# A change to a kernel

A Trainium2 kernel in raw Bass. Each change is traced through the code before it is run; then its result is given, and at the end why.

## The inputs

The reference program's inputs, by name, type and shape:

~~~text
L0_attn_x: float32 [16, 256, 128]
L0_attn_Wq: float32 [128, 128]
L0_attn_Wk: float32 [128, 128]
L0_attn_Wv: float32 [128, 128]
L0_ffn_ln1_w: float32 [128]
L0_ffn_ln1_b: float32 [128]
L0_ffn_ln2_w: float32 [128]
L0_ffn_ln2_b: float32 [128]
L0_ffn_w_qkv: float32 [128, 384]
L0_ffn_b_qkv: float32 [384]
L0_ffn_w_o: float32 [128, 128]
L0_ffn_b_o: float32 [128]
L0_ffn_w_gate: float32 [128, 8]
L0_ffn_w1: float32 [8, 128, 512]
L0_ffn_b1: float32 [8, 512]
L0_ffn_w2: float32 [8, 512, 128]
L0_ffn_b2: float32 [8, 128]
L1_attn_P_q: float32 [16, 128, 64]
L1_attn_P_k: float32 [16, 128, 64]
L1_attn_P_v: float32 [16, 128, 64]
L1_attn_P_o: float32 [16, 128, 64]
L1_ffn_gate_w: float32 [16, 128]
L1_ffn_w1: float32 [16, 128, 256]
L1_ffn_w2: float32 [16, 256, 128]
~~~

## The kernel

This version passes the check below. Parts that the changes do not touch are left out, as marked.

~~~python
from contextlib import ExitStack
import concourse.bass as bass
from concourse import mybir
F32 = mybir.dt.float32
F32R = mybir.dt.float32r
BF16 = mybir.dt.bfloat16
I32 = mybir.dt.int32
U32 = mybir.dt.uint32
ALU = mybir.AluOpType
ACT = mybir.ActivationFunctionType
AX = mybir.AxisListType
ds = bass.ds
P = 128
# ... lines 14 to 18 left out
x_first x_loaded w_loaded p_loaded moe_w_loaded ident_zero ident_ready consts_made zero_ready tables_zeroed dve_step
stats_taken spread_ready root_ready xn_ready yn_ready hb_ready
w_turned w_turned_copied pq_turned pq_copied pk_turned pk_copied a_made a_copied po_turned po_copied b1_turned b1_copied
xt_turned xt_copied qkv_done qk_split v_copied
s_ready s_reduced m_turned m_copied st_ready exp_done pv_done ct_copied ct_turned rec_done o_ready
ot_turned ot_copied wo_done h_added x_added rows_init
rt_turned rt_copied rt_logits rt_kept odds_ready sums_ready sums_kept slots_ready weights_ready
scattered x_in0 x_in1 up_in0 up_in1 down_in0 down_in1 e_turned e_copied e_half e_hidden e_gelu e_out e_added e_stored0 e_stored1
combined base_added
u_ready u_copied s0_ready s1_ready max0_ready max1_ready exp0_done exp1_done diag_masked diag_summed
share_ready v1_ready o1_ready o1_turned o1_copied y_ready y_added out_sent
""".split()
def build(nc, A, out):
    B, S, D = A["L0_attn_x"].shape
    NT = B * S // P
    QT = S // P
    HEADS = 16
    HD = D // HEADS
    GROUPS = 4
    UNITS = 8
    SCALE = 1.0 / float(HD) ** 0.5
    JOBS = 2 * B
    DK = A["L1_attn_P_q"].shape[2]
    DV = A["L1_attn_P_v"].shape[2]
    E0, _, F0 = A["L0_ffn_w1"].shape
    E1, _, F1 = A["L1_ffn_w1"].shape
    TOP = 2
    SLOTS = 256
    STEPS0 = NT * P * TOP // SLOTS + E0
    CAP = int(1.25 * NT * P * TOP / E1)
    CT = CAP // P
# ... lines 50 to 58 stand in the diff
            return into.enter_context(nc.sbuf_tensor(name, shape, dt))
        s = {n: ctx.enter_context(nc.semaphore(n)) for n in SEMAPHORES}
        rows_sent = [ctx.enter_context(nc.semaphore(f"rows_sent{j}")) for j in range(4)]
        m_sent = [ctx.enter_context(nc.semaphore(f"m_sent{j}")) for j in range(4)]
        xs_staged = [ctx.enter_context(nc.semaphore(f"xs_staged{j}")) for j in range(4)]
        x_in, up_in, down_in = ([s[f"{n}{p}"] for p in range(2)] for n in ("x_in", "up_in", "down_in"))
        e_stored = [s["e_stored0"], s["e_stored1"]]
        gathered = [ctx.enter_context(nc.semaphore(f"gathered{k}")) for k in range(8)]
        xg = [nc.dram_tensor("xg0", (ROWS0, D), F32).ap(), nc.dram_tensor("xg1", (ROWS1 + NT * P * TOP, D), F32).ap()]
        yg = [nc.dram_tensor("yg0", (ROWS0, D), F32).ap(), nc.dram_tensor("yg1", (ROWS1, D), F32).ap()]
        X = sb("X", [P, NT, D])
        XN = sb("XN", [P, NT, D])
        YN = sb("YN", [P, NT, D])
        HB = sb("HB", [P, NT, D])
        stats = sb("stats", [P, NT, 6])
        st = sb("st", [P, 6, NT])
        ident = sb("ident", [P, P])
        identb = sb("identb", [P, P], BF16)
        ones = sb("ones", [P, P])
        before = sb("before", [P, P])
        tri0 = sb("tri0", [P, 4, P], BF16)
        tri1 = sb("tri1", [P, 2, 2 * P], BF16)
        wo = sb("wo", [P, D])
        lnw = sb("lnw", [P, 4])
        bqk = sb("bqk", [P, 2])
        bv = sb("bv", [P, D])
        bo = sb("bo", [P, D])
        wqkv = [sb(f"wqkv{a}", [P, 3, D]) for a in range(2)]
        b1T = sb("b1T", [P, E0 * F0 // P])
        b2all = sb("b2all", [P, E0, D])
        wg = [sb("wg0", [P, E0]), sb("wg1", [P, E1])]
        AH = sb("AH", [P, HEADS, D])
        PoT = sb("PoT", [P, HEADS // 2, D])
        Pv = sb("Pv", [P, HEADS * DV])
        xs = [sb(f"xs{a}", [P, QT, D]) for a in range(2)]
        xT = [sb(f"xT{a}", [P, S]) for a in range(2)]
        revi = sb("revi", [P, E1], I32)
        rev = sb("rev", [P, E1])
        stepi = sb("stepi", [P, STEPS0], I32)
        stepf = sb("stepf", [P, STEPS0])
        dumpi = sb("dumpi", [P, NT, TOP], I32)
        dump = sb("dump", [P, NT, TOP])
        capi = sb("capi", [P, E1], I32)
        capb = sb("capb", [P, E1])
        top = sb("top", [P, TOP, NT])
        tj = sb("tj", [P, TOP, NT])
        tw = sb("tw", [P, TOP, NT])
        tmp = sb("tmp", [P, 4, NT])
        slot = sb("slot", [P, TOP, NT])
        slot_to = sb("slot_to", [P, TOP, NT], I32)
        slot_from = sb("slot_from", [P, TOP, NT], I32)
        cnt = sb("cnt", [P, 4, E0])
        cnti = sb("cnti", [P, E0], I32)
        emapf = sb("emapf", [P, STEPS0])
        emap = sb("emap", [P, STEPS0], I32)
        def expert_buffers(into):
            return [dict(x=sb(f"ex{p}", [P, CT, D], F32, into), w1=sb(f"ew1{p}", [P, F0], F32, into),
                         w2=sb(f"ew2{p}", [P, F0 // P, D], F32, into), xT=sb(f"exT{p}", [P, CAP], F32, into),
# ... lines 117 to 123 stand in the diff
        with ExitStack() as early:
            praw = sb("praw", [P, HEADS, DK], F32, early)
            kraw = sb("kraw", [P, HEADS, DK], F32, early)
            oraw = sb("oraw", [P, HEADS, DV], F32, early)
            PqT = sb("PqT", [P, HEADS // 2, D], F32, early)
            PkT = sb("PkT", [P, HEADS // 2, D], F32, early)
        with ExitStack() as routing:
            LG = sb("LG", [P, NT, E1], F32, routing)
            OH = sb("OH", [P, TOP, NT, E1], F32, routing)
            RK = sb("RK", [P, NT, E1], F32, routing)
            TA = sb("TA", [P, NT, E1], F32, routing)
            TB = sb("TB", [P, NT, E1], F32, routing)
            inside = sb("inside", [P, NT, E1], F32, routing)
            total = sb("total", [P, NT, E1], F32, routing)
            rT = [sb(f"rT{p}", [P, 4 * P], F32, routing) for p in range(3)]
        ex = expert_buffers(ctx)
        with ExitStack() as first:
            nat = [sb(f"nat{a}", [P, 4, S], F32R, first) for a in range(2)]
            rows = [sb(f"rows{j}", [P, GROUPS, 2, S], F32R, first) for j in range(4)]
            va = [sb(f"va{j}", [P, QT, HEADS, 32], F32, first) for j in range(4)]
            negm = [sb(f"negm{a}", [P, QT, HEADS], F32, first) for a in range(2)]
            mT = [sb(f"mT{a}", [HEADS, S], F32R, first) for a in range(2)]
            probs = sb("probs", [P, 2, 4, S], F32, first)
            ctxT = sb("ctxT", [P, 4, S], F32, first)
            rec = sb("rec", [P, 2 * HEADS], F32, first)
            o = sb("o", [P, QT, D], F32, first)
            oT = sb("oT", [P, S], F32, first)
        for p in range(2):
            ex[p]["g"] = sb(f"eg{p}", [P, 4, HALF])
        U = [sb(f"U{p}", [P, 4, S]) for p in range(2)]
        EX0 = [sb(f"EX0{p}", [P, 4, P]) for p in range(2)]
        EX1 = [sb(f"EX1{p}", [P, 4, S]) for p in range(2)]
        DG = [sb(f"DG{p}", [P, 2, 4, P]) for p in range(2)]
        nm = [sb(f"nm{p}", [P, 2, 4]) for p in range(2)]
        den = [sb(f"den{p}", [P, QT, HEADS]) for p in range(2)]
        num = [sb(f"num{p}", [P, QT, HEADS]) for p in range(2)]
        share = [sb(f"share{p}", [P, QT, HEADS]) for p in range(2)]
        O1 = sb("O1", [P, HEADS * DV])
        O1T = sb("O1T", [P, HEADS // 2, P])
        ps = ctx.enter_context(nc.psum_tensor("ps", [P, 8, 512], F32))
        ps_s, ps_t, ps_pv, ps_m = ps[:, 0:2, :], ps[:, 2:4, :], ps[:, 4:6, :], ps[:, 6:8, :]
        def flat(ap):
            return ap.rearrange("p a d -> p (a d)")
        block = ctx.enter_context(nc.Block())
        @block.sync
        def _(sp):
            xv = A["L0_attn_x"].rearrange("b (q p) d -> p (b q) d", p=P)
            step = NT // 4
            for i in range(4):
                sp.dma_start(X[:, i * step:(i + 1) * step, :], xv[:, i * step:(i + 1) * step, :]).then_inc(s["x_loaded" if i else "x_first"], 16)
            loads = [(wraw[:, i, :], A[n]) for i, n in enumerate(("L0_attn_Wq", "L0_attn_Wk", "L0_attn_Wv"))]
            loads += [(wqkv[1][:, :, :], A["L0_ffn_w_qkv"].rearrange("d (t e) -> d t e", t=3)), (wo[:, :], A["L0_ffn_w_o"])]
            loads += [(lnw[:, i:i + 1], A[n].rearrange("(d a) -> d a", a=1))
                      for i, n in enumerate(("L0_ffn_ln1_w", "L0_ffn_ln1_b", "L0_ffn_ln2_w", "L0_ffn_ln2_b"))]
            loads += [(bqk[:, t:t + 1], A["L0_ffn_b_qkv"][t * D:(t + 1) * D].rearrange("(e a) -> e a", a=1)) for t in range(2)]
            loads += [(bv[:, :], A["L0_ffn_b_qkv"][2 * D:3 * D].rearrange("(a e) -> a e", a=1).broadcast_to([P, D])),
                      (bo[:, :], A["L0_ffn_b_o"].rearrange("(a e) -> a e", a=1).broadcast_to([P, D])),
                      (b2all[:, :, :], A["L0_ffn_b2"].rearrange("(a e) d -> a e d", a=1).broadcast_to([P, E0, D])),
                      (b1raw[:, :], A["L0_ffn_b1"].rearrange("e (f p) -> (e f) p", p=P)),
                      (wg[0][:, :], A["L0_ffn_w_gate"]), (wg1raw[:, :], A["L1_ffn_gate_w"])]
# ... lines 184 to 194 stand in the diff
                src = (YN, XN)[pas]
                if not isinstance(q, int) or 4 * q + j >= 2:
                    sp.wait_ge(s["xt_turned"], 4 * q + j - 1)
                sp.dma_start(xs[j % 2][:, :, :], src[:, ds(8 * q + 2 * j - 2 * B * pas, 2), :]).then_inc(xs_staged[j], 16)
            def send_rows(q, j):
                q, j = q + j // 4, j % 4
                sp.wait_ge(s["qk_split"], 16 * q + 4 * j + 4)
                for g in range(GROUPS):
                    for role, part, side, m in ((0, 2, 0, 1), (0, 1, 1, 1), (1, 0, 0, 2), (2, 2, 0, 2)):
                        sp.dma_start(rows[j][role:P:4, g, side:side + m, :].bitcast(F32),
                                     nat[j % 2][32 * g:32 * g + 32, part:part + m, :].bitcast(F32)).then_inc(rows_sent[j], 16)
            def send_m(q, j):
                q, j = q + j // 4, j % 4
                sp.wait_ge(s["m_copied"], 4 * q + j + 1)
                for g in range(GROUPS):
                    sp.dma_start(rows[j][31:P:32, g, 0, :].bitcast(F32), mT[j % 2][4 * g:4 * g + 4, :].bitcast(F32)).then_inc(m_sent[j], 16)
            def job(pas, q, j, more=4):
                send_m(q, j + 1)
                if more >= 4:
                    stage(pas, q, j + 4)
                if more >= 3:
                    send_rows(q, j + 3)
            sp.wait_ge(s["yn_ready"], FIRST)
            stage(0, 0, 0)
            stage(0, 0, 1)
            sp.wait_ge(s["rows_init"], 12)
            send_rows(0, 0)
            stage(0, 0, 2)
            send_rows(0, 1)
            stage(0, 0, 3)
# ... lines 225 to 228 left out
            for pas in range(2):
                q0 = half_q * pas
                job(pas, q0, 0)
                with sp.Fori(q0, q0 + half_q - 2) as q:
# ... lines 233 to 239 left out
            sp.wait_ge(s["scattered"], 16 * NT * TOP)
            sp.wait_ge(s["weights_ready"], 1)
            def load_x(i, p):
                sp.dma_start(ex[p]["x"][:, 0:2, :], xg[0][ds(i * SLOTS, SLOTS), :].rearrange("(k p) d -> p k d", p=P)).then_inc(x_in[p], 16)
# ... lines 244 to 274 left out
            with sp.Fori(0, STEPS0 // 2 - 2) as h:
# ... lines 276 to 295 left out
            with sp.Fori(0, BEFORE // 2) as h:
                for p in range(2):
                    stage1(2 * h + p + 2, p)
            sp.wait_ge(s["scattered"], 32 * NT * TOP)
            sp.wait_ge(s["weights_ready"], 2)
            def load_tokens(e, p):
                sp.dma_start(ex[p]["x"][:, :, :], xg[1][ds(e * CAP, CAP), :].rearrange("(k p) d -> p k d", p=P)).then_inc(x_in[p], 16)
# ... lines 303 to 313 left out
            with sp.Fori(0, E1 // 2 - 1) as h:
# ... lines 315 to 324 left out
            with sp.Fori(BEFORE // 2, B // 2 - 1) as h:
# ... lines 326 to 328 left out
            for i in range(4):
                sp.wait_ge(s["combined"], TOP * NT + TOP * step * (i + 1))
# ... lines 331 to 333 left out
        def _(pool):
# ... lines 335 to 341 left out
            pool.memset(zeros[:, :], 0.0).then_inc(s["zero_ready"], 1)
            pool.affine_select(out=before[:, :], in_=before[:, :], compare_op=ALU.is_gt, fill=0.0, base=0,
                               pattern=[[1, P]], channel_multiplier=-1).then_inc(s["consts_made"], 1)
            pool.affine_select(out=tri0[:, :, :], in_=tri0[:, :, :], compare_op=ALU.is_ge, fill=NEVER, base=0,
                               pattern=[[0, 4], [-1, P]], channel_multiplier=1).then_inc(s["consts_made"], 1)
            pool.affine_select(out=tri1[:, :, :], in_=tri1[:, :, :], compare_op=ALU.is_ge, fill=NEVER, base=P,
                               pattern=[[0, 2], [-1, 2 * P]], channel_multiplier=1).then_inc(s["consts_made"], 1)
            pool.memset(ones[:, :], 1.0).then_inc(s["consts_made"], 1)
            pool.iota(revi[:, :], pattern=[[-1, E1]], base=E1, channel_multiplier=0).then_inc(s["consts_made"], 1)
            pool.iota(stepi[:, :], pattern=[[1, STEPS0]], base=0, channel_multiplier=0).then_inc(s["consts_made"], 1)
            pool.iota(dumpi[:, :, :], pattern=[[P * TOP, NT], [1, TOP]], base=ROWS1, channel_multiplier=TOP).then_inc(s["consts_made"], 1)
            pool.iota(capi[:, :], pattern=[[CAP, E1]], base=0, channel_multiplier=0).then_inc(s["consts_made"], 1)
            for j in range(4):
                pool.memset(rows[j][:, :, 0, :].bitcast(F32), 0.0).then_inc(s["rows_init"], 1)
                pool.memset(rows[j][:, :, 1, :].bitcast(F32), 1.0).then_inc(s["rows_init"], 1)
                pool.memset(va[j][:, :, :, :], 0.0).then_inc(s["ident_zero"], 1)
                pool.wait_ge(s["ident_zero"], 5 + j)
                pool.memset(va[j][:, :, :, HD:HD + 1], 1.0).then_inc(s["rows_init"], 1)
            def scatter(l, rows_of, n):
                t, k = n // TOP, n % TOP
                pool.indirect_dma_start(
                    out=xg[l], out_offset=bass.IndirectOffsetOnAxis(ap=slot_to[:, k, t:t + 1].bitcast(U32), axis=0),
                    in_=rows_of[:, t, :], in_offset=None).then_inc(s["scattered"], 16)
            def gather(l, n):
                t, k = n // TOP, n % TOP
                if n >= 8:
                    pool.wait_ge(s["combined"], TOP * NT * l + n - 7)
                pool.indirect_dma_start(
                    out=got[n % 8][:, :], out_offset=None, in_=yg[l],
                    in_offset=bass.IndirectOffsetOnAxis(ap=slot_from[:, k, t:t + 1].bitcast(U32), axis=0)).then_inc(gathered[n % 8], 16)
# ... lines 372 to 380 stand in the diff
            for p in range(2):
                pool.wait_ge(e_stored[p], 16 * (STEPS0 // 2))
            for n in range(TOP * NT):
                gather(0, n)
            def diagonal(n, p):
                pool.wait_ge(s["exp0_done"], n + 1)
                if not (isinstance(n, int) and n < 2):
                    pool.wait_ge(s["diag_summed"], n - 1)
                eye = ident[:, :].unsqueeze(1).broadcast_to([P, 4, P])
                pool.tensor_tensor(DG[p][:, 0], EX0[p][:, :, :], eye, ALU.mult).then_inc(s["diag_masked"], 1)
                pool.wait_ge(s["exp1_done"], n + 1)
                pool.tensor_tensor(DG[p][:, 1], EX1[p][:, :, P:2 * P], eye, ALU.mult).then_inc(s["diag_masked"], 1)
            for n in range(4 * BEFORE):
# ... lines 394 to 413 stand in the diff
                act.wait_ge(s["spread_ready"], r + 1)
                act.activation(st[:, 4, a:b], st[:, 3, a:b], ACT.Sqrt).then_inc(s["root_ready"], 1)
            act.wait_ge(s["ident_ready"], 1)
            act.activation(identb[:, :], ident[:, :], ACT.Copy).then_inc(s["consts_made"], 1)
            root(0, 0, FIRST)
            root(1, 0, FIRST)
            root(2, FIRST, NT)
            root(3, FIRST, NT)
            def exps(n, u, skip=False):
                act.wait_ge(s["st_ready"], 8 * n + u + 1)
                if not skip:
                    act.wait_ge(s["pv_done"], 8 * n + u - 1)
                act.activation(probs[:, u % 2, :, :], ps_t.rearrange("p b (g q) -> p (b g) q", g=2), ACT.Exp,
                               scale=SCALE).then_inc(s["exp_done"], 1)
            def experts():
                def gelu0(i, p):
                    e = act.value_load(emap[0:1, ds(i, 1)], min_val=0, max_val=E0 - 1)
                    act.wait_ge(s["e_hidden"], i + 1)
                    if not isinstance(i, int) or i >= 2:
                        act.wait_ge(s["e_out"], i - 1)
                    for f in range(F0 // P):
                        last = act.activation(ex[p]["g"][:, f, 0:SLOTS], ps[:, 2 * p + f // 2, (f % 2) * SLOTS:(f % 2 + 1) * SLOTS],
                                              ACT.Gelu_apprx_tanh, bias=b1T[:, ds(e * (F0 // P) + f, 1)])
                    last.then_inc(s["e_gelu"], 1)
                act.wait_ge(s["weights_ready"], 1)
                gelu0(0, 0)
                gelu0(1, 1)
                with act.Fori(1, STEPS0 // 2) as h:
                    for p in range(2):
                        gelu0(2 * h + p, p)
            def attention(pas):
# ... lines 445 to 450 left out
                        exps(n, u, new and u < 2)
                        if pas == 0 and not first and u == UNITS - 2:
                            copy_o(n - 1)
                    act.wait_ge(s["pv_done"], 8 * n + 8)
                    if not new:
                        act.wait_ge(s["ct_turned"], n)
                    act.activation(ctxT[:, :, :], ps_pv.rearrange("p b (c q) -> p (b c) q", c=2), ACT.Copy).then_inc(s["ct_copied"], 1)
                n0 = 4 * q0
                last3 = range(n0 + JOBS // 2 - 3, n0 + JOBS // 2)
                job(n0, True, pas == 0)
                if pas:
                    act.wait_ge(s["odds_ready"], 1)
                    act.activation(tmp[:, 1, :], tmp[:, 0, :], ACT.Exp).then_inc(s["odds_ready"], 1)
                with act.Fori(q0, q0 + JOBS // 8 - 1) as q:
                    for j in range(1, 5):
                        job(4 * q + j)
                if pas:
                    experts()
                for n in last3:
                    job(n)
                if pas == 0:
                    copy_o(last3[-1])
            def route(l):
                for n in range(NT // 4):
                    act.wait_ge(s["rt_turned"], NT // 4 * l + n + 1)
                    if n >= 3:
                        act.wait_ge(s["rt_logits"], NT // 4 * l + n - 2)
                    if l == 0:
                        act.activation(rT[n % 3][:, :], ps[:, ROW_BANKS[n % 3], :], ACT.Identity, scale=lnw[:, 2:3], bias=lnw[:, 3:4]).then_inc(s["rt_copied"], 1)
                    else:
# ... lines 481 to 486 stand in the diff
            act.activation(PqT[:, :, :], ps_s.rearrange("p b (c d) -> p (b c) d", d=D), ACT.Copy).then_inc(s["pq_copied"], 1)
            act.wait_ge(s["pk_turned"], 1)
            act.activation(PkT[:, :, :], ps_t.rearrange("p b (c d) -> p (b c) d", d=D), ACT.Copy).then_inc(s["pk_copied"], 1)
            act.wait_ge(s["po_turned"], 1)
            act.activation(PoT[:, :, :], ps_m.rearrange("p b (c d) -> p (b c) d", d=D), ACT.Copy).then_inc(s["po_copied"], 1)
            act.wait_ge(s["a_made"], 1)
            act.activation(AH[:, :, :].rearrange("p (c a) d -> p a c d", a=2), ps[:, 0:4, :].rearrange("p (a b) (c d) -> p a (b c) d", a=2, d=D), ACT.Copy, scale=float(DK) ** 0.5).then_inc(s["a_copied"], 1)
            root(5)
            route(1)
            act.wait_ge(s["odds_ready"], 3)
            act.activation(TA[:, :, :], LG[:, :, :], ACT.Exp, scale=-1.0).then_inc(s["odds_ready"], 1)
            def copy_u(b, g):
                if not (isinstance(b, int) and b == 0 and g < 2):
                    act.wait_ge(s["s1_ready"], 4 * b + g - 1)
                act.wait_ge(s["u_ready"], 5 * b + g + 2)
                act.activation(U[g % 2][:, :, :], ps_s.rearrange("p b (c q) -> p (b c) q", c=2), ACT.Copy).then_inc(s["u_copied"], 1)
            def exps1(b, g, p):
                n, gp = 4 * b + g, g % 2
                if not (isinstance(b, int) and b == 0 and g < 2):
                    act.wait_ge(s["diag_masked"], 2 * n - 2)
                act.wait_ge(s["max0_ready"], n + 1)
                for i in range(4):
                    last = act.activation(EX0[gp][:, i, :], ps[:, 2, i * P:(i + 1) * P], ACT.Exp, bias=nm[gp][:, 0, i:i + 1],
                                          accum_out=den[p][:, 0, 4 * g + i:4 * g + i + 1])
                last.then_inc(s["exp0_done"], 1)
                act.wait_ge(s["max1_ready"], n + 1)
                for i in range(4):
                    last = act.activation(EX1[gp][:, i, :], ps[:, 3 + i // 2, (i % 2) * S:(i % 2 + 1) * S], ACT.Exp, bias=nm[gp][:, 1, i:i + 1],
                                          accum_out=den[p][:, 1, 4 * g + i:4 * g + i + 1])
                last.then_inc(s["exp1_done"], 1)
            def ahead(b, g):
                copy_u(b + (g + 2) // 4, (g + 2) % 4)
            def sequence(b, p, last=False):
                if not (isinstance(b, int) and b < 2):
                    act.wait_ge(s["share_ready"], b - 1)
                for g in range(4):
                    exps1(b, g, p)
                    if not (last and g >= 2):
                        ahead(b, g)
# ... lines 526 to 536 left out
            sequence(0, 0)
            sequence(1, 1)
            sequence(2, 0)
            with act.Fori(1, BEFORE // 2) as h:
                for p in (1, 0):
                    sequence(2 * h + 2 - p, p)
            for e in range(E1):
                gelu1(e, e % 2)
            with act.Fori(BEFORE // 2, B // 2 - 1) as h:
                for p in (1, 0):
                    sequence(2 * h + 2 - p, p)
            sequence(B - 1, 1, last=True)
        @block.vector
        def _(dve):
# ... lines 551 to 596 left out
            def attention(pas):
# ... lines 598 to 645 left out
                def add(n):
# ... lines 647 to 653 left out
                    else:
                        dve.wait_ge(s["o_ready"], 4 * n + 4)
                        x = X[:, ds(2 * n - 2 * B, 2), :]
                        dve.tensor_tensor(x, x, o[:, :, :], ALU.add).then_inc(s["x_added"], 1)
                        dve.wait_ge(s["x_added"], n - B + 1)
# ... lines 659 to 674 left out
                def job(q, j, more, first=False, chain=None, steps_each=0):
                    n, p = 4 * q + j, j % 2
                    of = pas if not isinstance(n, int) else (n + 3) // (JOBS // 2)
                    for u in range(UNITS):
# ... lines 679 to 682 left out
                        for _ in range(steps_each):
                            next(chain, None)
# ... lines 685 to 695 left out
                        if isinstance(n, int) and n > n0 + JOBS // 2 - 4 and pas == 1 and u % 2:
                            combine(0, 2 * (n - n0 - JOBS // 2 + 3) + u // 4, u // 2 % 2)
# ... lines 698 to 700 left out
                chain = ranking(0) if pas else iter(())
                if pas == 0:
                    dve.wait_ge(s["hb_ready"], 1)
                job(q0, 0, 3, True, chain, 3)
                if pas:
                    for j in range(1, 5):
                        job(q0, j, 3, False, chain, 2)
                    for _ in chain:
                        pass
                with dve.Fori(q0 + pas, last) as q:
# ... lines 711 to 718 left out
            def experts():
# ... lines 720 to 736 left out
                with dve.Fori(1, STEPS0 // 2 - 1) as h:
# ... lines 738 to 742 left out
            def combine(l, half, parity):
                h = 2 * half + parity
                added, last = (("x_added", h + 1), ("y_added", 2 * h + 2))[l]
                dve.wait_ge(s[added], last)
                for n in range(4):
                    t, k = n // 2, n % 2
                    x = flat(X[:, ds(2 * h + t, 1), :])
                    dve.wait_ge(gathered[4 * parity + n], 16 * (NT // 4 * l + half + 1))
                    if k:
                        dve.wait_ge(s["combined"], TOP * NT * l + 4 * h + n)
                    dve.scalar_tensor_tensor(out=x, in0=got[4 * parity + n][:, :], scalar=tw[:, k, ds(2 * h + t, 1)], in1=x,
                                             op0=ALU.mult, op1=ALU.add).then_inc(s["combined"], 1)
                    if k and l == 0:
                        dve.wait_ge(s["combined"], 4 * h + n + 1)
                        take_stats(X, 2 * h + t)
            attention(0)
            dve.wait_ge(s["h_added"], B)
# ... lines 760 to 773 left out
            def ranking(l):
# ... lines 775 to 783 left out
                for k in range(TOP):
# ... lines 785 to 860 left out
                else:
                    then(dve.tensor_scalar(tb if a is ta else ta, rk, float(CAP), None, ALU.is_lt))
                    yield
                    ok = tb if a is ta else ta
# ... lines 865 to 867 left out
                for k in range(TOP):
# ... lines 869 to 885 left out
                        yield
                        then(dve.tensor_tensor(slot[:, k, :], slot[:, k, :], tj[:, k, :], ALU.mult))
                        yield
                    else:
                        then(dve.tensor_copy(slot_to[:, k, :], slot[:, k, :]))
                        yield
                    then(dve.tensor_copy(slot_from[:, k, :], slot[:, k, :]))
                    yield
                dve.tensor_copy(tmp[:, 3, :], top[:, 0, :]).then_inc(s["slots_ready"], 1)
                if l == 0:
                    dve.wait_ge(s["odds_ready"], 2)
                    then(dve.tensor_scalar(tmp[:, 2, :], tmp[:, 1, :], 1.0, None, ALU.add))
                    yield
                    then(dve.reciprocal(tw[:, 0, :], tmp[:, 2, :]))
                    yield
                    then(dve.tensor_tensor(tw[:, 1, :], tw[:, 0, :], tmp[:, 1, :], ALU.mult))
                    yield
                else:
                    then(dve.tensor_tensor(tmp[:, 1, :], top[:, 0, :], top[:, 1, :], ALU.add))
                    yield
                    then(dve.tensor_scalar(tmp[:, 1, :], tmp[:, 1, :], 1e-6, None, ALU.add))
                    yield
                    then(dve.reciprocal(tmp[:, 2, :], tmp[:, 1, :]))
                    yield
                    for k in range(TOP):
                        then(dve.tensor_tensor(tw[:, k, :], top[:, k, :], tmp[:, 2, :], ALU.mult))
                        yield
                        then(dve.tensor_tensor(tw[:, k, :], tw[:, k, :], tj[:, k, :], ALU.mult))
                        yield
                then(dve.tensor_copy(tmp[:, 0, :], tw[:, 0, :]))
# ... lines 916 to 921 stand in the diff
            for h in range(12, NT // 2):
                combine(0, h // 2, h % 2)
            layer_norm(5, X, XN, "xn_ready", 2 * NT, 4 * NT)
            route(1)
            def turn_l1(b, p):
                dve.wait_ge(s["u_ready"], 5 * b + 1)
                dve.tensor_copy(xT[p][:, :], ps_s[:, 0, 0:S]).then_inc(s["u_copied"], 1)
            def maxima(b, g):
                n, gp = 4 * b + g, g % 2
                if not (isinstance(n, int) and n < 2):
                    dve.wait_ge(s["exp1_done"], n - 1)
                dve.wait_ge(s["s0_ready"], n + 1)
                dve.tensor_reduce(nm[gp][:, 0, :], ps[:, 2, :].rearrange("p (i k) -> p i k", i=4), AX.X, ALU.max, negate=True).then_inc(s["max0_ready"], 1)
                dve.wait_ge(s["s1_ready"], n + 1)
                dve.tensor_reduce(nm[gp][:, 1, :], ps[:, 3:5, :].rearrange("p b (i k) -> p (b i) k", i=2), AX.X, ALU.max, negate=True).then_inc(s["max1_ready"], 1)
            def diagonal(b, g, p):
                n, gp = 4 * b + g, g % 2
                dve.wait_ge(s["diag_masked"], 2 * n + 2)
                dve.tensor_reduce(num[p][:, :, 4 * g:4 * g + 4], DG[gp][:, :, :, :], AX.X, ALU.add).then_inc(s["diag_summed"], 1)
            def shares(b, p):
                dve.wait_ge(s["exp1_done"], 4 * b + 4)
                dve.wait_ge(s["diag_summed"], 4 * b + 4)
                dve.reciprocal(share[p][:, :, :], den[p][:, :, :]).then_inc(s["rec_done"], 1)
                dve.wait_ge(s["rec_done"], JOBS + b + 1)
                dve.tensor_tensor(share[p][:, :, :], share[p][:, :, :], num[p][:, :, :], ALU.mult).then_inc(s["share_ready"], 1)
                dve.wait_ge(s["share_ready"], b + 1)
            def weigh(b, k, p):
                dve.wait_ge(s["v1_ready"], 2 * b + k + 1)
                dve.tensor_tensor(O1[:, :].rearrange("p (h v) -> p h v", h=HEADS), ps[:, 5:7, :].rearrange("p b (h v) -> p (b h) v", v=DV),
                                  share[p][:, k, :].unsqueeze(2).broadcast_to([P, HEADS, DV]), ALU.mult).then_inc(s["o1_ready"], 1)
            def copy_o(b, k):
                dve.wait_ge(s["o1_turned"], 2 * b + k + 1)
                dve.tensor_copy(O1T[:, :, :], ps[:, 5:7, :].rearrange("p b (c t) -> p (b c) t", t=P)).then_inc(s["o1_copied"], 1)
            def add_y(b, k):
                dve.wait_ge(s["y_ready"], 2 * b + k + 1)
                x = flat(X[:, ds(2 * b + k, 1), :])
                dve.tensor_tensor(x, ps[:, 7, 0:D], x, ALU.add).then_inc(s["y_added"], 1)
            def experts1():
                def turn1(e, p):
                    dve.wait_ge(s["e_turned"], STEPS0 + e + 1)
                    dve.tensor_copy(ex[p]["xT"][:, :], ps[:, 0:2, :].rearrange("p b n -> p (b n)")[:, 0:CAP]).then_inc(s["e_copied"], 1)
                def add1(e, p, h):
                    dve.wait_ge(s["e_out"], STEPS0 + e + 1)
                    dve.wait_ge(e_stored[p], 16 * (STEPS0 // 2) + 16 * h)
                    dve.tensor_copy(ex[p]["y"][:, :, :], ps[:, 6:8, :].rearrange("p b (k d) -> p (b k) d", d=D)[:, 0:CT, :]).then_inc(s["e_added"], 1)
                turn1(0, 0)
                with dve.Fori(0, E1 // 2 - 1) as h:
                    for p in range(2):
                        turn1(2 * h + p + 1, 1 - p)
                        add1(2 * h + p, p, h)
# ... lines 972 to 978 stand in the diff
                maxima(b, 0)
                rank()
                if prev:
                    diagonal(b - 1, 3, 1 - p)
                    shares(b - 1, 1 - p)
                    weigh(b - 1, 0, 1 - p)
                    copy_o(b - 1, 0)
                maxima(b, 1)
                rank()
                if prev:
                    weigh(b - 1, 1, 1 - p)
                    add_y(b - 1, 0)
                if nxt:
                    turn_l1(b + 1, 1 - p)
                diagonal(b, 0, p)
                if pair is not None:
                    combine(1, *pair)
                maxima(b, 2)
                rank()
                if prev:
                    copy_o(b - 1, 1)
                diagonal(b, 1, p)
                if pair is not None:
                    combine(1, pair[0] + pair[1], 1 - pair[1])
                maxima(b, 3)
                rank()
# ... lines 1005 to 1012 stand in the diff
            for b in range(1, RANKED):
                sequence(b, b % 2, chain=chain, steps_each=6)
            for _ in chain:
                pass
            with dve.Fori(RANKED // 2, BEFORE // 2) as h:
# ... lines 1018 to 1036 stand in the diff
            pe.wait_ge(s["w_loaded"], 16 * W_LOADS)
            for t in range(3):
                pe.transpose(ps_pv[:, 0, t * D:(t + 1) * D], wraw[:, t, :], ident[:, :])
            pe.transpose(ps_pv[:, 1, 0:E1], wg1raw[:, :], ident[0:E1, 0:E1])
            nb = E0 * F0 // P
            pe.transpose(ps_pv[:, 1, E1:E1 + nb], b1raw[:, :], ident[0:nb, 0:nb]).then_inc(s["w_turned"], 1)
            def attention(pas):
                q0 = JOBS // 8 * pas
                n0 = 4 * q0
                def turn_x(q, j):
                    q, j = q + j // 4, j % 4
                    pe.wait_ge(xs_staged[j], 16 * q + 16)
                    for k in range(QT):
                        last = pe.transpose(ps_m[:, 1, k * P:(k + 1) * P], xs[j % 2][:, k, :], ident[:, :])
                    last.then_inc(s["xt_turned"], 1)
                def project(q, j):
                    w = wqkv[1 - (pas if not isinstance(q, int) else (4 * q + j) // (JOBS // 2))]
                    pe.wait_ge(s["xt_copied"], 4 * q + j + 1)
                    for t in range(2):
                        pe.matmul(ps_m[:, 1, t * S:(t + 1) * S], w[:, t, :], xT[j % 2][:, :], start=True, stop=True)
                    for k in range(QT):
                        last = pe.matmul(ps_m[:, 0, S + k * P:S + (k + 1) * P], xT[j % 2][:, k * P:(k + 1) * P], w[:, 2, :], start=True, stop=True)
                    last.then_inc(s["qkv_done"], 1)
                def scores(n, j, u, dst=ps_s, ahead=0):
                    c, ip, sq = u // 4, u // 2 % 2, u % 2
                    if not isinstance(n, int) or 8 * n + u > ahead:
                        pe.wait_ge(s["s_reduced"], 8 * n + u - ahead)
                    for dg in range(2):
                        for di in range(2):
                            r = slice(32 * (2 * ip + di), 32 * (2 * ip + di) + 31)
                            last = pe.matmul(dst[:, di, dg * S:(dg + 1) * S], rows[j][r, 2 * c + dg, 0, sq * P:(sq + 1) * P],
# ... lines 1068 to 1074 left out
                def scores_t(n, j, u):
                    c, ip, kt = u // 4, u // 2 % 2, u % 2
                    if not (isinstance(n, int) and n == 0 and u == 0):
                        pe.wait_ge(s["exp_done"], 8 * n + u)
# ... lines 1079 to 1084 left out
                def values(n, j, u):
                    c, ip, kt = u // 4, u // 2 % 2, u % 2
                    pe.wait_ge(s["exp_done"], 8 * n + u + 1)
# ... lines 1088 to 1111 left out
                def job(q, j, more, first=False):
# ... lines 1113 to 1116 left out
                    for u in range(UNITS):
# ... lines 1118 to 1141 left out
                        if not first:
                            if u == 4:
                                projected(n + 4 if more >= 3 else 2 * B)
# ... lines 1145 to 1172 left out
                with pe.Fori(q0, last) as q:
# ... lines 1174 to 1176 left out
                if pas:
# ... lines 1178 to 1180 left out
                    projected(2 * B)
# ... lines 1182 to 1194 left out
            def experts():
# ... lines 1196 to 1232 left out
                with pe.Fori(1, STEPS0 // 2 - 1) as h:
# ... lines 1234 to 1268 left out
            pe.wait_ge(s["h_added"], B)
# ... lines 1270 to 1272 left out
            pe.wait_ge(s["x_added"], B)
# ... lines 1274 to 1331 left out
            def experts1():
# ... lines 1333 to 1360 left out
                with pe.Fori(0, E1 // 2 - 1) as h:
# ... lines 1362 to 1371 left out
            def sequence(b, p, h_next, prev=True, nxt=True):
                scores1(b, 0, p)
                if prev:
                    values1(b - 1, 0, 1 - p)
                keys(b, 2, p)
                if prev:
                    turn_o(b - 1, 0)
                scores1(b, 1, p)
                if prev:
                    values1(b - 1, 1, 1 - p)
                keys(b, 3, p)
                if prev:
                    output1(b - 1, 0)
                if nxt:
                    turn_x1(b + 1, 1 - p, h_next)
                scores1(b, 2, p)
                if prev:
                    turn_o(b - 1, 1)
                if nxt:
                    keys(b + 1, 0, 1 - p)
                if isinstance(b, int) and b == 0:
                    sums(1, ps[:, 5, 0:NT * E1], ps[:, 6, 0:NT * E1])
                scores1(b, 3, p)
                if prev:
                    output1(b - 1, 1)
                if nxt:
                    keys(b + 1, 1, 1 - p)
# ... lines 1399 to 1401 left out
            sequence(0, 0, 0, prev=False)
            pe.wait_ge(s["sums_kept"], 2)
            with pe.Fori(0, BEFORE // 2) as h:
                sequence(2 * h + 1, 1, h + 1)
                sequence(2 * h + 2, 0, h + 1)
            pe.wait_ge(s["u_copied"], 5 * BEFORE + 3)
            pe.wait_ge(s["exp1_done"], 4 * BEFORE)
            pe.wait_ge(s["o1_copied"], 2 * BEFORE - 2)
            pe.wait_ge(s["y_added"], 2 * BEFORE - 2)
            experts1()
            pe.wait_ge(s["e_added"], STEPS0 + E1)
            with pe.Fori(BEFORE // 2, B // 2 - 1) as h:
                sequence(2 * h + 1, 1, h + 1)
                sequence(2 * h + 2, 0, h + 1)
            sequence(B - 1, 1, 0, nxt=False)
            for k in range(QT):
                values1(B - 1, k, 1)
                turn_o(B - 1, k)
                output1(B - 1, k)
# ... lines 1421 to 1438 left out
~~~

## The check

Each version is built for the chip and then run in the instruction-level simulator with its race detector on. The run must end, and the outputs must be finite and agree with the reference within bounds. A version can fail by a data race, a semaphore race, a deadlock, NaN or inf, wrong values, a read of memory that it has not written, or a refusal by the build. The simulator fills memory that was never written with NaN and refuses most reads of bytes that still belong to an earlier tile.

## Change 1, to the kernel above

~~~diff
--- before.py
+++ after.py
@@ -50,9 +50,10 @@
     ROWS0 = STEPS0 * SLOTS
     ROWS1 = E1 * CAP
     HALF = CAP // 2
+    ZEROINGS = (ROWS0 + ROWS1) // 1024
     FIRST = 8
     RANKED = 3
-    BEFORE = 11
+    BEFORE = 9
     assert S == 256 and D == P and CAP % P == 0 and F0 == 512 and F1 == 256 and ROWS0 % P == 0
     with ExitStack() as ctx:
         def sb(name, shape, dt=F32, into=ctx):
@@ -117,7 +118,7 @@
                          y=sb(f"ey{p}", [P, CT, D], F32, into)) for p in range(2)]
         got = [sb(f"got{k}", [P, D]) for k in range(8)]
         with ExitStack() as early:
-            zeros = sb("zeros", [P, 2048], F32, early)
+            zeros = sb("zeros", [P, 1024], F32, early)
             wraw = sb("wraw", [P, 3, D], F32, early)
             b1raw = sb("b1raw", [E0 * F0 // P, P], F32, early)
             wg1raw = sb("wg1raw", [E1, D], F32, early)
@@ -184,11 +185,6 @@
             for dst, src in loads:
                 sp.dma_start(dst, src).then_inc(s["w_loaded"], 16)
             assert len(loads) == W_LOADS
-            sp.wait_ge(s["zero_ready"], 1)
-            for table, n in ((xg[0], ROWS0), (xg[1], ROWS1)):
-                v = table[0:n, :].rearrange("(p r) c -> p (r c)", p=P)
-                for c in range(0, n, 2048):
-                    sp.dma_start(v[:, c:c + 2048], zeros[:, :]).then_inc(s["tables_zeroed"], 16)
             def stage(pas, q, j):
                 q, j = q + j // 4, j % 4
                 pas = pas if not isinstance(q, int) else q // (JOBS // 8)
@@ -372,9 +368,19 @@
             pool.wait_ge(s["xn_ready"], NT)
             pool.wait_ge(s["w_loaded"], 16 * W_LOADS)
             pool.tensor_tensor(HB[:, :, :], XN[:, :, :], bo[:, :].unsqueeze(1).broadcast_to([P, NT, D]), ALU.add).then_inc(s["hb_ready"], 1)
+            pool.wait_ge(s["zero_ready"], 1)
+            pool.wait_ge(s["exp_done"], 1)
+            sent = 0
+            for table, n in ((xg[0], ROWS0), (xg[1], ROWS1)):
+                v = table[0:n, :].rearrange("(p r) c -> p (r c)", p=P)
+                for c in range(0, n, 1024):
+                    if sent:
+                        pool.wait_ge(s["tables_zeroed"], 16 * sent)
+                    pool.dma_start(v[:, c:c + 1024], zeros[:, :]).then_inc(s["tables_zeroed"], 16)
+                    sent += 1
             pool.wait_ge(s["h_added"], B)
             pool.tensor_tensor(X[:, :, :], X[:, :, :], HB[:, :, :], ALU.add).then_inc(s["base_added"], 1)
-            pool.wait_ge(s["tables_zeroed"], 160)
+            pool.wait_ge(s["tables_zeroed"], 16 * sent)
             pool.wait_ge(s["slots_ready"], 1)
             for n in range(TOP * NT):
                 scatter(0, YN, n)
@@ -394,20 +400,18 @@
                 if n == 4 * RANKED:
                     pool.wait_ge(s["slots_ready"], 2)
                 diagonal(n, n % 2)
-                m = n - 4 * RANKED
-                for m in range(max(2 * m, 0), min(max(2 * m + 2, 0), TOP * NT)):
+                m = 3 * (n - 4 * RANKED)
+                for m in range(max(m, 0), min(max(m + 3, 0), TOP * NT)):
                     scatter(1, XN, m)
             for p in range(2):
                 pool.wait_ge(e_stored[p], 16 * (STEPS0 // 2 + E1 // 2))
-            m = 0
+            sent = 0
             for n in range(4 * BEFORE, 4 * B):
                 diagonal(n, n % 2)
                 if n % 4 or n == 4 * BEFORE:
-                    for m in range(m, min(m + 4, TOP * NT)):
+                    for m in range(sent, min(sent + 4, TOP * NT)):
                         gather(1, m)
-                    m += 1
-            for m in range(m, TOP * NT):
-                gather(1, m)
+                    sent = min(sent + 4, TOP * NT)
         @block.scalar
         def _(act):
             def root(r, a=0, b=NT):
@@ -481,6 +485,7 @@
                         act.activation(rT[n % 3][:, :], ps[:, ROW_BANKS[n % 3], :], ACT.Copy).then_inc(s["rt_copied"], 1)
             attention(0)
             root(4)
+            act.wait_ge(s["tables_zeroed"], 16 * ZEROINGS)
             route(0)
             attention(1)
             act.wait_ge(s["pq_turned"], 1)
@@ -916,6 +921,7 @@
                 yield
                 dve.tensor_copy(tmp[:, 1, :], tw[:, 1, :]).then_inc(s["weights_ready"], 1)
                 dve.wait_ge(s["weights_ready"], l + 1)
+            dve.wait_ge(s["tables_zeroed"], 16 * ZEROINGS)
             route(0)
             dve.wait_ge(s["base_added"], 1)
             attention(1)
@@ -972,7 +978,7 @@
                 turn1(E1 - 1, 1)
                 add1(E1 - 2, 0, E1 // 2 - 1)
                 add1(E1 - 1, 1, E1 // 2 - 1)
-            def sequence(b, p, prev=True, nxt=True, pair=None, chain=None, steps_each=0):
+            def sequence(b, p, prev=True, nxt=True, pair=None, chain=None, steps_each=0, late=None):
                 def rank():
                     for _ in range(steps_each):
                         next(chain, None)
@@ -1005,8 +1011,10 @@
                 if prev:
                     add_y(b - 1, 1)
                 diagonal(b, 2, p)
-                if pair is not None and nxt:
+                if pair is not None:
                     combine(1, pair[0] + 1, pair[1])
+                if late is not None:
+                    combine(1, late // 2, late % 2)
             turn_l1(0, 0)
             chain = ranking(1)
             sequence(0, 0, prev=False, chain=chain, steps_each=6)
@@ -1018,19 +1026,18 @@
                 for p in (1, 0):
                     sequence(2 * h + 2 - p, p)
             experts1()
-            with dve.Fori(BEFORE // 2, B // 2 - 1) as h:
+            with dve.Fori(BEFORE // 2, BEFORE // 2 + 2) as h:
                 sequence(2 * h + 1, 1, pair=(3 * h - 3 * (BEFORE // 2), 0))
                 sequence(2 * h + 2, 0, pair=(3 * h - 3 * (BEFORE // 2) + 1, 1))
-            pair = 3 * (B - 1 - BEFORE)
-            sequence(B - 1, 1, nxt=False, pair=(pair // 2, 0))
+            for b in range(BEFORE + 4, B):
+                sequence(b, b % 2, nxt=(b < B - 1), late=b - 1)
             diagonal(B - 1, 3, 1)
             shares(B - 1, 1)
             for k in range(QT):
                 weigh(B - 1, k, 1)
                 copy_o(B - 1, k)
                 add_y(B - 1, k)
-            for h in range(pair + 2, NT // 2):
-                combine(1, h // 2, h % 2)
+            combine(1, (B - 1) // 2, (B - 1) % 2)
         @block.tensor
         def _(pe):
             pe.wait_ge(s["ident_ready"], 1)
~~~

### Trace

1. The diff, hunk by hunk.
 - Constants: adds `ZEROINGS`, and `BEFORE` goes 11 → 9.
 - `zeros` shrinks to [P, 1024], which moves every later `early` buffer down 4096 bytes.
 - Sync loses its table zeroing.
 - Pool gains the zeroing, on semaphore `tables_zeroed`, and waits `16 * sent`.
 - Pool's `scatter(1, ...)` goes at three per diagonal instead of two. The `gather(1, ...)` loop is rewritten with `sent`.
 - Scalar and vector wait on `tables_zeroed` before `route(0)`.
 - Vector `sequence` gains `late`. The third `combine` loses its `nxt` condition.
 - The vector tail becomes two loop trips plus `for b in range(BEFORE + 4, B)` with `late=b - 1`, then one final combine.

2. Sizes. The old `tables_zeroed` wait of 160 means ten DMAs. Each slice `v[:, c:c + 2048]` had to match `zeros`, so ROWS0 and ROWS1 are multiples of 2048. With `NT = 2B`, ROWS1 is about 640B, so B is a multiple of 16. B = 16 gives 10240, or five chunks. ROWS0 = 8192 + 256·E0 is five chunks at E0 = 8. Old vector code ran units 0..11 in two trips and began `pair` at 3·(B−12) = 12, which fits B = 16, NT = 32, TOP·NT = 64.

3. Zeroing count. The new loop sends 10 + 10 = 20 DMAs, and `ZEROINGS` = 20480 // 1024 = 20. Source and destination are both [128, 1024]. Each DMA waits for `16 * sent` first, so increments of two DMAs never mix on the semaphore. The waits for 320 can be met.

4. Can the zeroing hang? Pool waits `zero_ready` (its own memset) and `exp_done` ≥ 1, from the scalar engine's first job. Vector needs `hb_ready` before job 0, and Pool increments that earlier. Vector and scalar wait for 320 only after `attention(0)`, and Pool's zeroing loop waits on nothing of theirs beyond that first exp. This closes.

5. Who writes over `zeros`? `early` and `routing` start at one address, so `zeros` (bytes 0..4095) lies under `LG` and part of `OH`, and later `ex[0]["x"]` and `w1`. The vector and scalar engines wait for 320 before `route(0)`. `load_x` waits `scattered`, which follows Pool's `pool.wait_ge(s["tables_zeroed"], 16 * sent)`. The loads of `w1` are left out.

6. The moved buffers. `PqT` goes from about 23040 to 18944 relative to `early`, assuming DK = DV = 64. It now lies over the used parts of `ex[1]["xT"]` and `ex[1]["y"]`. Old `oraw` covered the same bytes. The loads of praw, kraw and oraw and their waits are left out, so nothing is concluded beyond a small residue of doubt.

7. Halves of layer 1 with BEFORE = 9. Vector runs 0, 1, 2, then `Fori(1, 4)`: 3..8. Scalar runs the same. PE runs 0 and then `Fori(0, 4)`: 1..8. PE waits `u_copied` ≥ 48: turn_l1 0..9 gives 10 and copy_u gives 2 + 36 = 38, total 48. `o1_copied` ≥ 16 and `y_added` ≥ 16 match eight finished predecessors. This closes.

8. Scatter. At n = 12, `m = 0` gives 0..2. At n = 11, `range(0, 0)` is empty. At n = 20, m = 24 gives 24..26. At n = 33, 63 alone is sent. At n = 34, `range(66, 64)` is empty. All 64 are sent before n = 36, after `slots_ready` ≥ 2. `scattered` reaches 2048 as Sync expects.

9. Vector combine coverage, with unit h = 2·half + parity. Sequence 9, pair (0,0): units 0, 1, 2. Sequence 10, pair (1,1): 3, 4, 5. Sequence 11, pair (3,0): 6, 7, 8. Sequence 12, pair (4,1): 9, 10, 11. Then late = 12, 13, 14 in sequences 13, 14, 15, and the final call does 15. Each unit once. `y_added` for late = b−1 needs 2b, reached by `add_y(b - 1, 1)` just before. Coverage and data order close.

10. Does Pool's gather schedule fit that later pace? Groups of four (group k = gathers 4k..4k+3) are issued after diagonals 36, 37, 38, 39 (groups 0..3), 41, 42, 43 (4..6), 45, 46, 47 (7..9), 49, 50, 51 (10..12), 53, 54, 55 (13..15). `pool.wait_ge(s["combined"], TOP * NT * l + n - 7)` makes group k begin only once unit k−2 has begun, and finish once that unit is complete.

11. First trip: group 0 and group 1 have no wait. Vector's `diagonal(9, 0)` needs n = 36, then unit 0 runs. After n = 38, group 2 needs unit 0, which is done. Unit 2 then finds its data. Middle trip, sequence 11: group 7 after n = 45 needs unit 5, done in sequence 10. Group 8 after 46 needs unit 6, done after `diagonal(11, 0)`. Both pass.

12. Sequence 13: group 12 after n = 51 needs unit 10, done. Group 13 after n = 53 needs unit 11, done. Group 14 after n = 54 needs unit 12. Vector reaches `late=12` after `diagonal(13, 2)`, which needs only n = 54 masked, so unit 12 completes and Pool moves to n = 55.

13. At n = 55, Pool runs `diagonal(55, 1)`, leaving `diag_masked` at 112. Since 55 % 4 is 3, it issues group 15. Gather 60 waits `combined` ≥ 64 + 60 − 7 = 117. Layer 0 gives 64 and units 0..12 give 52, total 116. The 117th is the first combine of unit 13.

14. Unit 13 is `late=13`, at the end of vector `sequence(14)`. Earlier in that sequence stands `diagonal(b, 0, p)`, which waits `diag_masked` ≥ 2·56 + 2 = 114. Only Pool increments that semaphore, in `diagonal(56, 0)`, which comes after gather 60 on Pool's queue. Pool's wait blocks what follows it. The Trainium skill's page on the GPSIMD engine allows overlap only of started instructions between cores and gives no passage around a wait. Vector waits for Pool and Pool for Vector.

15. Would the old schedule have closed the same way? There group 15 came after n = 63, the last diagonal, and units 12 and 13 ran inside sequence 15 after its diagonals 0 and 1. No masking stood behind the gather. The new pacing creates the cycle.

16. Ranking: the cycle of steps 13 and 14 holds on every schedule, with 116 against 117 and 112 against 114. The unseen waits of steps 5 and 6 could give an earlier race, and nothing printed shows one. The forecast is a hang late in layer 1, with Pool at gather 60 and Vector in sequence 14.

Verdict before the run: it deadlocks (chance of passing: 3 in 100).

### Result

The version deadlocked.

~~~text
DeadlockException: Deadlock detected!
simulate(): machine quiescent with 24 timeline(s) still parked — deadlock:
  Core 0: PL waits for DVE, DVE waits for PL.
  The program has branches, so an instruction said to be still to come may never run.
  Core 0: PL is stuck at I-2433 (RegisterMove, just before kernel.py:365): combined (Sem176) is 116 and must be >= 117. DVE I-7279 (TensorScalarPtr, kernel.py:758) would add 1, but comes 12 instructions after I-7258, where DVE is stuck; 11 more instructions would add to it.
  Core 0: DVE is stuck at I-7258 (TensorReduce, kernel.py:946): diag_masked (Sem186) is 112 and must be >= 114. PL I-2449 (TensorTensor, kernel.py:396) would add 1, but comes 9
~~~

## Trying a fix

Steps 13 and 14 found it: PL's `combined` at 116 of 117 is gather 60 of group 15, DVE's `diag_masked` at 112 of 114 is `diagonal(14, 0)`. The message is cut after "9". From sequence 13, gathers must slow to one group per `late` unit.

~~~diff
--- before.py
+++ after.py
@@ -409,5 +409,5 @@
             for n in range(4 * BEFORE, 4 * B):
                 diagonal(n, n % 2)
-                if n % 4 or n == 4 * BEFORE:
+                if n % 4 == 2 or n < 4 * (BEFORE + 4) and (n % 4 or n == 4 * BEFORE):
                     for m in range(sent, min(sent + 4, TOP * NT)):
                         gather(1, m)
~~~

Groups 0 to 12 stay put. Groups 13, 14 and 15 follow diagonals 54, 58 and 62 and need units 11, 12 and 13, finished in sequences 12, 13 and 14. Units 13, 14 and 15 still find their data, and 13 + 3 groups make all 64 gathers. The remaining risk is a fault hidden behind the hang, such as a race over the moved early buffers or in the left-out tail. Chance of passing: 86 in 100.

The patched version passed the check.

The pass confirms that the hang is gone in the simulator; the patched version was not run on a chip. The patch cures the fault and adds no wait, but gives up issuing groups 13 and 14 after n = 53 and 54. "Gathers must slow to one group per `late` unit" is too strong: those two groups had already got through, and by the counts moving group 15 alone behind n = 58 would do (not run).

## Why change 1 failed

The deciding rule comes from the code: each engine meets its waits in program order, so a refill may wait only for a combine that needs no masking queued behind that refill. Before the change the last group stood behind every masking on Pool's queue, which kept these lines safe. These are ordinary semaphore waits, so a chip would hang too (not run).

The trace in hindsight. The forecast was right, and steps 13 and 14 decided it. Step 15 holds too. Step 6 is false about the move: the kernel has two `with ExitStack() as early:` blocks, and the one with `zeros` closes before the one with `praw` to `PkT` opens. So the smaller `zeros` moves only `wraw`, `b1raw` and `wg1raw`, and `PqT` stays where it was; "every later `early` buffer" in step 1 is too wide for the same reason. By the reuse of addresses that step 5 relies on, `praw` also lies over `zeros`, which step 5 missed; the lines that load `praw` are left out. Steps 5 and 6 leaned on left-out loads and waits, and step 6 also assumed DK = DV = 64; the patched version passed with the same buffer layout, so no fault from it showed in the simulator. The moved zeroing and the three scatters per diagonal passed in the same run, though neither was tested alone.

To carry over. When a change moves the consumers of a ring of buffers later, recompute, for each refill on the producer's queue, which consumer it waits for, and check that this consumer does not first need work queued behind the refill.
